# A change to a kernel

A Trainium2 kernel in raw Bass. Each change is traced through the code before it is run; then its result is given, and at the end why.

## The inputs

The reference program's inputs, by name, type and shape:

~~~text
x: float32 [128, 32, 128]
ctx_1024: float32 [128, 257, 128]
mask_1x1xSxS2_ik0: int32 [1, 1, 32, 257]
L0_xattn_Wq: float32 [128, 128]
L0_xattn_bq: float32 [128]
L0_xattn_Wk: float32 [128, 128]
L0_xattn_bk: float32 [128]
L0_xattn_Wv: float32 [128, 128]
L0_xattn_bv: float32 [128]
L0_xattn_Wo: float32 [128, 128]
L0_xattn_bo: float32 [128]
L0_attn_u_w: float32 [128, 384]
L0_attn_u_b: float32 [384]
L0_attn_v_w: float32 [128, 384]
L0_attn_v_b: float32 [384]
L0_attn_o_w: float32 [384, 128]
L0_attn_o_b: float32 [128]
L0_attn_pos_w: float32 [1, 64]
L0_attn_pos_b: float32 [64]
L0_attn_lw0: float32 [64, 64]
L0_attn_lb0: float32 [64]
L0_attn_lw1: float32 [64, 64]
L0_attn_lb1: float32 [64]
L0_attn_lw2: float32 [64, 64]
L0_attn_lb2: float32 [64]
L0_attn_out_w: float32 [64, 384]
L0_attn_out_b: float32 [384]
L0_ffn_gate_weight: float32 [8, 128]
L0_ffn_w_gate: float32 [8, 64, 128]
L0_ffn_w_up: float32 [8, 64, 128]
L0_ffn_w_down: float32 [8, 128, 64]
L0_ffn_ws_gate: float32 [128, 128]
L0_ffn_ws_up: float32 [128, 128]
L0_ffn_ws_down: float32 [128, 128]
L1_xattn_Wq: float32 [128, 128]
L1_xattn_bq: float32 [128]
L1_xattn_Wk: float32 [128, 128]
L1_xattn_bk: float32 [128]
L1_attn_W_in: float32 [512, 128]
L1_attn_conv_w: float32 [256, 1, 4]
L1_attn_conv_b: float32 [256]
L1_attn_W_x: float32 [33, 256]
L1_attn_W_dt: float32 [256, 1]
L1_attn_b_dt: float32 [256]
L1_attn_A_log: float32 [16]
L1_attn_D_param: float32 [256]
L1_attn_W_out: float32 [128, 256]
L1_attn_ln_g: float32 [256]
L1_attn_ln_b: float32 [256]
L1_ffn_P_w: float32 [64, 128]
L1_ffn_U1: float32 [12, 64]
L1_ffn_U2: float32 [12, 64]
L1_ffn_U3: float32 [12, 64]
L1_ffn_W1: float32 [12, 128, 128]
L1_ffn_W2: float32 [12, 128, 128]
L1_ffn_b2: float32 [12, 128]
~~~

## The kernel

This version passes the check below. Parts that the changes do not touch are left out, as marked.

~~~python
import numpy as np
from contextlib import ExitStack
import concourse.bass as bass
import concourse.mybir as mybir
F32 = mybir.dt.float32
BF16 = mybir.dt.bfloat16
I32 = mybir.dt.int32
ALU = mybir.AluOpType
ACT = mybir.ActivationFunctionType
AX = mybir.AxisListType
P = 128
NB, S, D = 128, 32, 128
S2 = 257
BT = P // S
T = NB // BT
BANK = 512
EPS = 1e-5
XH, XD = 16, 8
CH = 4
# ... lines 20 to 24 left out
    def sem(name):
        g.sems.append(nc.alloc_semaphore(f"{prefix}_{name}"))
        return g.sems[-1]
# ... lines 28 to 33 left out
    def sb(name, shape, dt=F32):
        return ctx.enter_context(nc.sbuf_tensor(f"{prefix}_{name}", shape, dt))
# ... lines 36 to 40 left out
        sem = sem_maker(nc, g, "ld")
        x_in, stats_done = sem("x_in"), sem("stats_done")
        block = ctx.enter_context(nc.Block())
        @block.sync
        def _(sp):
            sp.dma_start(g.x[:, :, :], g.dram["x"].rearrange("(t b) s d -> (b s) t d", b=BT)).then_inc(x_in, 16)
            sp.dma_start(g.ident[:, :], g.dram["c_ident"]).then_inc(x_in, 16)
            sp.wait_ge(x_in, 32)
        @block.vector
        def _(dve):
            dve.wait_ge(x_in, 32)
            with dve.Fori(0, T) as t:
                nc.vector.bn_stats(g.bn[:, t, :], g.x[:, t, :]).then_inc(stats_done, 1)
            dve.wait_ge(stats_done, T)
def norm_coefficients(nc, g, act, dve, step, w, width=D):
# ... lines 56 to 73 left out
def stage_cross0(nc, g):
    scale = 1.0 / float(np.sqrt(XD))
    with ExitStack() as ctx:
        sem = sem_maker(nc, g, "x0")
        sb, ps = tensor_makers(nc, ctx, "x0")
        w_qkv = sb("w_qkv", [P, 3, D])
        w_o = sb("w_o", [P, D])
        w_om = sb("w_om", [P, CH, D])
        cols = sb("cols", [P, 3])
# ... lines 83 to 92 left out
        ctx_t = [sb(f"ctx_t{p}", [P, BT * S2]) for p in range(2)]
# ... lines 94 to 97 left out
        kT = [sb(f"kT{p}", [P, BT * S2]) for p in range(2)]
# ... lines 99 to 108 left out
        ctx_last = sb("ctx_last", [P, BT, CH])
        rsum_b = sb("rsum_b", [P, BT * CH, S])
        lnw = sb("lnw", [P, 4, T])
# ... lines 112 to 114 left out
        m_ps = ps("m_ps", [P, BANK])
        w_in, mask_in = sem("w_in"), sem("mask_in")
        ctx_in = [sem(f"ctx_in{p}") for p in range(2)]
        one_ready = sem("one_ready")
        prep_dve, prep_pe, ln_step = sem("prep_dve"), sem("prep_pe"), sem("ln_step")
        xn_ready, xnT_psum, xnT_sb = sem("xn_ready"), sem("xnT_psum"), sem("xnT_sb")
        qT_psum, q_sb, qblk_sb = sem("qT_psum"), sem("q_sb"), sem("qblk_sb")
        k_psum, k_sb = sem("k_psum"), sem("k_sb")
        tails_psum, tails_sb = sem("tails_psum"), sem("tails_sb")
        v_psum, v_sb = sem("v_psum"), sem("v_sb")
# ... lines 125 to 128 left out
        ctx_last_sb, rsum_b_sb = sem("ctx_last_sb"), sem("rsum_b_sb")
        o_done, o_sb, on_sb = sem("o_done"), sem("o_sb"), sem("on_sb")
        biased = sem("biased")
        out_psum, x_sb, stats_sb = sem("out_psum"), sem("x_sb"), sem("stats_sb")
        block = ctx.enter_context(nc.Block())
# ... lines 134 to 146 left out
            def load(t, p):
                sp.dma_start(ctx_t[p][:, :].rearrange("d (b k) -> d b k", b=BT),
                             g.dram["ctxT"][bass.ds(t * BT, BT)].rearrange("b d k -> d b k")).then_inc(ctx_in[p], 16)
# ... lines 150 to 199 left out
        def _(pe):
            mm, tr = nc.tensor.matmul, nc.tensor.transpose
            def fill_xnT(t):
                pe.wait_ge(xn_ready, t + 1)
                tr(m_ps[:, 0:P], xn[:, :], g.ident[:, :]).then_inc(xnT_psum, 1)
            def fill_qT(t):
                pe.wait_ge(xnT_sb, t + 1)
# ... lines 207 to 225 stand in the diff
                    ins = mm(m_ps[:, j * D:(j + 1) * D], ctx_t[p][:, b * S2 + k * P:b * S2 + k * P + P],
                             w_qkv[:, 2, :], start=True, stop=True)
                ins.then_inc(v_psum, 1)
# ... lines 229 to 235 stand in the diff
                    mm(s_ps[u % 2][:, j, 0:S2], qblk[p][:, c * P:(c + 1) * P], kT[p][:, b * S2:(b + 1) * S2],
# ... lines 237 to 248 left out
                ins.then_inc(pT_psum, 1)
# ... lines 250 to 255 stand in the diff
                    for j in range(2):
# ... lines 257 to 279 left out
            def tile(t, p, prev, nxt):
                for u in range(UN):
# ... lines 282 to 289 left out
                        turn(t, p, u - 1)
# ... lines 291 to 296 stand in the diff
                            fill_ptail(1 - p)
                    if u == 1 and prev:
# ... lines 299 to 303 left out
                    if u == 3:
                        if prev:
# ... lines 306 to 311 stand in the diff
                        pe.wait_ge(q_sb, t + 2)
                        fill_k(t + 1, 1 - p, 0)
# ... lines 314 to 320 stand in the diff
            pe.wait_ge(prep_dve, 8)
            mm(m_ps[:, 0:D], bv_b[:, :], w_o[:, :], start=True, stop=True).then_inc(prep_pe, 1)
# ... lines 323 to 332 stand in the diff
            with pe.Fori(0, T // 2 - 1) as i:
# ... lines 334 to 364 left out
            def tile(t, p, prev, nxt):
                for u in range(UN):
                    exps(t, p, u)
                    if u == 1 and prev:
                        copy_o(t - 1)
                    if u in (4, 5) and nxt:
                        copy_k(t + 1, 1 - p, u - 4)
                    if u in (6, 7) and nxt:
                        copy_v(t + 1, 1 - p, u - 6)
# ... lines 374 to 386 left out
        def _(dve):
            vec = nc.vector
            def norm(t):
                vec.tensor_scalar(xn[:, :], g.x[:, t, :], g.rstd[:, bass.ds(t, 1)], g.shift[:, bass.ds(t, 1)],
                                  ALU.mult, ALU.add).then_inc(xn_ready, 1)
# ... lines 392 to 394 left out
            def copy_q(t):
                if not (isinstance(t, int) and t == 0):
                    dve.wait_ge(qblk_sb, t)
                dve.wait_ge(qT_psum, t + 1)
# ... lines 399 to 407 stand in the diff
                dve.wait_ge(scores_psum, t * UN + u + 1)
                vec.tensor_reduce(neg_max[p][:, 2 * u:2 * u + 2], s_ps[u % 2][:, :, 0:S2], AX.X, ALU.max,
# ... lines 410 to 436 left out
            def tile(t, p, prev, nxt):
                if nxt:
                    norm(t + 1)
                for u in range(UN):
# ... lines 441 to 452 left out
                            recip(t - 1, 1 - p)
                    if u == 2 and prev:
# ... lines 455 to 469 stand in the diff
            vec.tensor_tensor(w_om[:, :, :], w_o[:, :].unsqueeze(1).to_broadcast([P, CH, D]),
                              headmask[:, :].unsqueeze(2).to_broadcast([P, CH, D]), ALU.mult).then_inc(prep_dve, 1)
# ... lines 472 to 479 left out
            norm(0)
            dve.wait_ge(prep_pe, 1)
            vec.tensor_tensor(out_bias[:, :], m_ps[:, 0:D], bo_b[:, :], ALU.add).then_inc(prep_dve, 1)
            copy_xnT(0)
            copy_q(0)
            copy_tails(0, 0)
            tile(0, 0, False, True)
            with dve.Fori(0, T // 2 - 1) as i:
# ... lines 488 to 497 left out
def split_row(vec, dve, done, base, src, masks, work, out):
    hi, rest, f = work
    n = [base]
    def run(ins):
        ins.then_inc(done, 1)
        n[0] += 1
        dve.wait_ge(done, n[0])
    run(vec.tensor_copy(hi, src))
    run(vec.tensor_tensor(rest, src, hi, ALU.subtract))
    run(vec.tensor_scalar(f, hi, masks[:, 0:1], None, ALU.mult))
    run(vec.tensor_copy(hi, rest))
    run(vec.tensor_tensor(rest, rest, hi, ALU.subtract))
    run(vec.scalar_tensor_tensor(f, hi, masks[:, 1:2], f, ALU.mult, ALU.add))
    run(vec.tensor_copy(hi, rest))
    run(vec.scalar_tensor_tensor(f, hi, masks[:, 2:3], f, ALU.mult, ALU.add))
    run(vec.tensor_copy(out, f))
    return n[0]
E1 = 3 * D
R0 = 64
CB = E1 // P
SRMS_EPS = 1e-8
GAMMA = 0.99
def stage_mixer0(nc, g):
    with ExitStack() as ctx:
        sem = sem_maker(nc, g, "m0")
        sb, ps = tensor_makers(nc, ctx, "m0")
        w_uv = sb("w_uv", [P, 2, E1])
# ... lines 525 to 533 stand in the diff
        cdft = sb("cdft", [S, 3, P])
# ... lines 535 to 543 left out
        lnw = sb("lnw", [P, 4, T])
# ... lines 545 to 548 left out
        gated, gT = sb("gated", [P, E1]), sb("gT", [P, E1])
        m_ps = ps("m_ps", [P, BANK])
        t_ps = ps("t_ps", [P, BANK])
        uv_ps = [ps(f"uv_ps{n}", [P, BANK]) for n in range(2)]
        f_ps = [ps(f"f_ps{n}", [P, BANK]) for n in range(3)]
        y_ps = ps("y_ps", [P, BANK])
        w_in, line, ln_step, ready, bias_step = sem("w_in"), sem("line"), sem("ln_step"), sem("ready"), sem("bias_step")
        xn_ready, xnT_psum, xnT_sb = sem("xn_ready"), sem("xnT_psum"), sem("xnT_sb")
# ... lines 557 to 562 stand in the diff
            return g.dram[name].rearrange("(a n) -> a n", a=1)
        @block.sync
        def _(sp):
            def load(dst, src):
                sp.dma_start(dst, src).then_inc(w_in, 16)
            load(w_uv[:, 0, :], g.dram["L0_attn_u_w"])
            load(w_uv[:, 1, :], g.dram["L0_attn_v_w"])
# ... lines 570 to 576 stand in the diff
            load(cdft[:, :, :], g.dram["c_cdft"])
            load(pos[:, :], g.dram["c_pos"])
            load(pos_w[:, 0, :], g.dram["L0_attn_pos_w"])
            load(pos_w[:, 1, :], row("L0_attn_pos_b"))
            for n in range(3):
                load(lw[:, n, :], g.dram[f"L0_attn_lw{n}"])
            load(lb[:, :, :].rearrange("a n r -> a (n r)"), g.dram["c_lb"])
            load(out_w[:, :], g.dram["L0_attn_out_w"])
            load(out_b[:, :], row("L0_attn_out_b"))
        ROUND = 8
        @block.tensor
# ... lines 588 to 594 stand in the diff
                width = R0 if n < 4 else E1
# ... lines 596 to 598 left out
                mm(m_ps[0:S, 0:width], ones1[:, 0:S], bias, start=False, stop=True).then_inc(line, 1)
# ... lines 600 to 606 left out
            pe.wait_ge(bias_step, 9)
            def turn_xn(t):
                pe.wait_ge(xn_ready, t + 1)
                tr(m_ps[:, 0:P], xn[:, :], g.ident[:, :]).then_inc(xnT_psum, 1)
            def uv(t):
# ... lines 612 to 618 stand in the diff
# ... lines 619 to 631 left out
# ... lines 632 to 639 stand in the diff
                if nxt:
                    turn_xn(t + 1)
                transform(t)
                if nxt:
                    pe.wait_ge(u_sb, t + 1)
                    uv(t + 1)
                if prev:
                    if nxt:
                        pe.wait_ge(xnT_sb, t + 2)
                    project(t - 1)
                back(t)
                turn_gated(t)
# ... lines 652 to 662 left out
        def _(act):
# ... lines 664 to 673 left out
            def copy_gT(t):
                act.wait_ge(gT_psum, t + 1)
                nc.scalar.activation(gT[:, :], t_ps[:, 0:E1], ACT.Copy).then_inc(gT_sb, 1)
# ... lines 677 to 683 left out
# ... lines 684 to 694 stand in the diff
                dve.wait_ge(line, k + 3)
                vec.tensor_scalar(rr[:, n, 1:2], rr[:, n, 0:1], SRMS_EPS, None, ALU.add).then_inc(line, 1)
# ... lines 697 to 703 left out
            vec.tensor_copy(coef[:, :], m_ps[0:S, 0:E1]).then_inc(line, 1)
            dve.wait_ge(line, 4 * ROUND + 3)
            for n in range(3):
# ... lines 707 to 713 stand in the diff
# ... lines 714 to 716 left out
            def products(t):
                dve.wait_ge(sums_psum, t + 1)
                for n in range(3):
                    vec.tensor_tensor(prod[:, n, :], f_ps[n][:, 0:E1], mult[:, n, :], ALU.mult).then_inc(prod_sb, 1)
            def gate(t, p):
                dve.wait_ge(y_psum, t + 1)
# ... lines 723 to 728 stand in the diff
            def tile(t, p, prev, nxt):
                if nxt:
                    copy_xnT(t + 1)
                products(t)
                if nxt and not (isinstance(t, int) and t == T - 2):
                    norm(t + 2)
                if prev:
                    add_out(t - 1)
                gate(t, p)
# ... lines 738 to 750 left out
GT = 4
NG = T // GT
TOK = GT * P
NE, EI = 8, 64
RC = NE * EI // P
# ... lines 756 to 774 left out
    run(vec.tensor_copy(parts[0], hi), last=False)
    run(vec.tensor_tensor(rest, value, hi, ALU.subtract))
    run(vec.tensor_copy(hi, rest))
    run(vec.tensor_copy(parts[1], hi), last=False)
    run(vec.tensor_tensor(parts[2], rest, hi, ALU.subtract))
def stage_experts0(nc, g):
    with ExitStack() as ctx:
        sem = sem_maker(nc, g, "e0")
# ... lines 783 to 789 stand in the diff
        scores = sb("scores", [P, GT, NE + 8 - TOP0])
        r = {"sorted": sb("sorted", [P, GT, 8]), "taken": sb("taken", [P, GT, 8]),
             "marked": sb("marked", [P, GT, NE + 8 - TOP0]), "sel": sb("sel", [P, GT, NE])[:, :, :]}
# ... lines 793 to 799 stand in the diff
        g_ps = [ps(f"g_ps{p}", [P, BANK]) for p in range(2)]
        u_ps = [ps(f"u_ps{p}", [P, BANK]) for p in range(2)]
        w_ps = [ps(f"w_ps{p}", [P, BANK]) for p in range(2)]
        o_ps = ps("o_ps", [P, BANK])
        w_in, ln_step, pads = sem("w_in"), sem("ln_step"), sem("pads")
        xn_ready, xT_psum, xT_sb = sem("xn_ready"), sem("xT_psum"), sem("xT_sb")
        logits_psum, scores_sb, route = sem("logits_psum"), sem("scores_sb"), sem("route")
        wT_psum, wT_sb = sem("wT_psum"), sem("wT_sb")
# ... lines 808 to 810 left out
        N_LOADS = 5
        ROUTE_STEPS = 2 * GT + 13
        block = ctx.enter_context(nc.Block())
        @block.sync
        def _(sp):
            sp.dma_start(w_g[:, :, :].rearrange("p h n -> p (h n)"), g.dram["L0_gate_T"]).then_inc(w_in, 16)
            sp.dma_start(w_u[:, :, :].rearrange("p h n -> p (h n)"), g.dram["L0_up_T"]).then_inc(w_in, 16)
            sp.dma_start(w_d[:, :, :], g.dram["L0_down_T"].rearrange("(h p) n -> p h n", p=P)).then_inc(w_in, 16)
            sp.dma_start(w_r[:, :], g.dram["L0_ffn_gate_weight_T"]).then_inc(w_in, 16)
            sp.dma_start(spread[:, :, :].rearrange("r h n -> r (h n)"), g.dram["c_spread0"]).then_inc(w_in, 16)
# ... lines 821 to 901 left out
        def _(dve):
# ... lines 903 to 911 left out
            def routing(n):
# ... lines 913 to 928 left out
# ... lines 929 to 935 stand in the diff
                wait(dve, down, n * HC + h - 1)
                first = vec.tensor_tensor(hid[b][:, :], gate[b][:, :], u_ps[b][:, :], ALU.mult)
                if h < RC:
                    first.then_inc(mid_sb, 1)
                    dve.wait_ge(mid_sb, n * RC + h + 1)
                    vec.tensor_tensor(hid[b][:, :], hid[b][:, :], w_ps[b][:, :], ALU.mult).then_inc(hid_sb, 1)
# ... lines 942 to 950 left out
            def group(n, p, prev, nxt):
                for h in range(HC):
# ... lines 953 to 962 left out
                    if nxt and h == 4:
# ... lines 964 to 971 stand in the diff
# ... lines 972 to 991 left out
def stage_cross1(nc, g):
    inv = 1.0 / 32.0
    with ExitStack() as ctx:
        sem = sem_maker(nc, g, "x1")
        sb, ps = tensor_makers(nc, ctx, "x1")
        w_q, w_k = sb("w_q", [P, D]), sb("w_k", [P, D])
        cols = sb("cols", [P, 2])
        lnw = sb("lnw", [P, 4, T])
        ctx_t = [sb(f"ctx_t{p}", [P, BT, S2]) for p in range(2)]
# ... lines 1001 to 1012 left out
        w_in, ln_step = sem("w_in"), sem("ln_step")
        ctxT_in, ctx_in = ([sem(f"{n}{p}") for p in range(2)] for n in ("ctxT_in", "ctx_in"))
        xn_ready, xT_psum, xT_sb, q_psum, q_sb = (sem(n) for n in ("xn_ready", "xT_psum", "xT_sb", "q_psum", "q_sb"))
# ... lines 1016 to 1018 left out
        block = ctx.enter_context(nc.Block())
        W_LOADS = 4
# ... lines 1021 to 1095 left out
        def _(act):
            def step(t, p):
                o = 1 - p
                if inside(t + 2):
                    act.wait_ge(q_psum, t + 3)
                    nc.scalar.activation(qT[p][:, :], q_ps[:, 0:P], ACT.Identity, bias=cols[:, 0:1]).then_inc(q_sb, 1)
                if inside(t + 3):
                    act.wait_ge(xT_psum, t + 4)
                    nc.scalar.activation(xnT[o][:, :], x_ps[:, 0:P], ACT.Copy).then_inc(xT_sb, 1)
                if inside(t):
                    act.wait_ge(bias_sb, t + 1)
                    nc.scalar.activation(probs[p][:, :], s_ps[p][:, 0:S2], ACT.Exp, scale=inv, bias=bias[:, p:p + 1],
                                         accum_out=sums[:, p:p + 1]).then_inc(exp_sb, 1)
            norm_coefficients(nc, g, act, None, ln_step, lnw)
            act.wait_ge(w_in, 16 * W_LOADS)
            pipeline(act, step, 3, 0)
# ... lines 1112 to 1149 left out
DI, NS, TAPS = 256, 16, 4
DB = DI // P
# ... lines 1152 to 1156 left out
LN_Q = 4
def stage_scan1(nc, g):
    with ExitStack() as ctx:
        sb = tensor_makers(nc, ctx, "sc")[0]
# ... lines 1161 to 1166 left out
def scan_inputs(nc, g, uz, dt, xd):
    with ExitStack() as ctx:
        sem = sem_maker(nc, g, "si")
        sb, ps = tensor_makers(nc, ctx, "si")
        w_in_T = sb("w_in_T", [P, 2 * DI])
        taps = sb("taps", [P, TAPS, DI])
        w_c = sb("w_c", [P, TAPS, DI])
# ... lines 1174 to 1181 stand in the diff
        u = [sb(f"u{p}", [P, 2 * DI]) for p in range(2)]
        uT = [sb(f"uT{p}", [P, DI]) for p in range(2)]
# ... lines 1184 to 1190 stand in the diff
        block = ctx.enter_context(nc.Block())
        W_LOADS = 7
# ... lines 1193 to 1207 stand in the diff
            def step(t, p):
                if inside(t + 2):
                    pe.wait_ge(xn_ready, t + 3)
                    wait(pe, xT_sb, t + 2)
                    tr(x_ps[:, 0:P], xn[p % 2][:, :], g.ident[:, :]).then_inc(xT_psum, 1)
                if inside(t + 1):
                    pe.wait_ge(xT_sb, t + 2)
                    wait(pe, u_sb, t)
                    out = c_ps[(p + 1) % 2]
# ... lines 1217 to 1223 stand in the diff
                    pe.wait_ge(u_sb, t + 1)
# ... lines 1225 to 1228 left out
                if inside(t - 1):
                    pe.wait_ge(uT_sb, t)
                    wait(pe, xd_sb, t - 1)
# ... lines 1232 to 1238 stand in the diff
            def step(t, p):
# ... lines 1240 to 1242 left out
                    nc.scalar.activation(u[(p + 1) % 2][:, :], c_ps[(p + 1) % 2][:, :], ACT.Silu).then_inc(u_sb, 1)
# ... lines 1244 to 1249 stand in the diff
            for q in range(LN_Q):
# ... lines 1251 to 1261 left out
        def _(pool):
            def keep(t, p):
                pool.wait_ge(u_sb, t + 1)
                pool.sem_inc(waited, 1)
                nc.gpsimd.tensor_copy(uz[:, t, :], u[p][:, :]).then_inc(uz_sb, 1)
            with pool.Fori(0, T // 2) as i:
                keep(i * 2, 0)
                keep(i * 2 + 1, 1)
            pool.wait_ge(uz_sb, T)
        @block.vector
        def _(dve):
            vec = nc.vector
            def step(t, p):
                if inside(t + 3):
                    wait(dve, xT_psum, t + 2)
                    vec.tensor_scalar(xn[(p + 1) % 2][:, :], g.x[:, t + 3, :], g.rstd[:, bass.ds(t + 3, 1)],
                                      g.shift[:, bass.ds(t + 3, 1)], ALU.mult, ALU.add).then_inc(xn_ready, 1)
                if inside(t):
                    dve.wait_ge(uT_psum, t + 1)
                    vec.tensor_copy(uT[p % 2][:, :], u_ps[:, 0:DI]).then_inc(uT_sb, 1)
                if inside(t - 1):
                    dve.wait_ge(xd_psum, t)
                    vec.tensor_copy(xd[:, t - 1, :], d_ps[:, 0:XW]).then_inc(xd_sb, 1)
# ... lines 1285 to 1300 stand in the diff
                dve.wait_ge(ln_sb, q + 1)
                vec.scalar_tensor_tensor(dt[:, s, :], dt[:, s, :], 0.0, soft[:, s, :], ALU.max, ALU.add).then_inc(soft_sb, 1)
                dve.wait_ge(soft_sb, q + 1)
                vec.tensor_scalar(dt[:, s, :], dt[:, s, :], 1e-4, 10.0, ALU.max, ALU.min).then_inc(clip_sb, 1)
            dve.wait_ge(clip_sb, LN_Q)
def scan_states(nc, g, uz, dt, xd):
    with ExitStack() as ctx:
        sem = sem_maker(nc, g, "ss")
        sb, ps = tensor_makers(nc, ctx, "ss")
# ... lines 1310 to 1321 left out
        block = ctx.enter_context(nc.Block())
        @block.sync
        def _(sp):
            sp.dma_start(a[:, :], g.dram["L1_attn_A_log"].rearrange("(a n) -> a n", a=1).to_broadcast([P, NS])).then_inc(a_in, 16)
        @block.gpsimd
        def _(pool):
# ... lines 1328 to 1332 left out
            def add(t, p, q):
# ... lines 1334 to 1475 left out
        def _(pe):
            def unit(t, p, q):
                pe.wait_ge(h_sb, t * NQ + q + 1)
                pe.wait_ge(diag_sb, t * NQ + q + 1)
                if q == 0:
                    wait(pe, y_sb, t - 1)
                for m in range(NH):
                    ins = nc.tensor.matmul(y_ps[p][:, 0:DI], diag[q][:, m, :], h[q][:, m, :],
                                           start=(q == 0 and m == 0), stop=(q == NQ - 1 and m == NH - 1))
                ins.then_inc(y_psum, 1)
            for t in range(2):
                for q in range(NQ):
                    unit(t, t, q)
            with pe.Fori(1, T // 2) as i:
                for p in range(2):
                    for q in range(NQ):
                        unit(i * 2 + p, p, q)
# ... lines 1493 to 1495 left out
        sem = sem_maker(nc, g, "so")
        sb, ps = tensor_makers(nc, ctx, "so")
        ln_g, ln_b, d_p = sb("ln_g", [P, DI]), sb("ln_b", [P, DI]), sb("d_p", [P, DI])
        w_o = sb("w_o", [P, DB, D])
        lnw = sb("lnw", [P, 4, T])
# ... lines 1501 to 1505 left out
        w_in, stats, ln_step = sem("w_in"), sem("stats"), sem("ln_step")
        du_sb, skip_sb, yn_sb, mul_sb, add_sb, v_sb = (sem(n) for n in ("du_sb", "skip_sb", "yn_sb", "mul_sb", "add_sb", "v_sb"))
        vT_psum, vT_sb, o_psum, x_sb, moments = (sem(n) for n in ("vT_psum", "vT_sb", "o_psum", "x_sb", "moments"))
        block = ctx.enter_context(nc.Block())
        W_LOADS = 4
# ... lines 1511 to 1513 left out
        def _(sp):
            for dst, name in ((ln_g, "ln_g"), (ln_b, "ln_b"), (d_p, "D_param")):
                row = g.dram[f"L1_attn_{name}"].rearrange("(a n) -> a n", a=1)
                sp.dma_start(dst[:, :], row.to_broadcast([P, DI])).then_inc(w_in, 16)
            sp.dma_start(w_o[:, :, :], g.dram["L1_attn_W_out_T"].rearrange("(c p) n -> p c n", p=P)).then_inc(w_in, 16)
        @block.gpsimd
        def _(pool):
            def skips(n, p):
                wait(pool, add_sb, n - 1)
                nc.gpsimd.tensor_tensor(skip[p][:, :, :], uz[:, bass.ds(n * LN_Q, LN_Q), 0:DI], every(d_p), ALU.mult).then_inc(du_sb, 1)
                pool.wait_ge(du_sb, n + 1)
                nc.gpsimd.tensor_tensor(skip[p][:, :, :], skip[p][:, :, :], every(ln_b), ALU.add).then_inc(skip_sb, 1)
            pool.wait_ge(w_in, 16 * W_LOADS)
            skips(0, 0)
            skips(1, 1)
            with pool.Fori(1, NGS // 2) as i:
                skips(i * 2, 0)
                skips(i * 2 + 1, 1)
# ... lines 1532 to 1571 left out
        def _(act):
            norm_coefficients(nc, g, act, None, ln_step, lnw, DI)
            def copy(n, p):
                act.wait_ge(vT_psum, n + 1)
                for b in range(2):
                    nc.scalar.activation(vT[p][:, b, :], t_ps[:, b, :], ACT.Copy).then_inc(vT_sb, 1)
            with act.Fori(0, NGS // 2) as i:
                copy(i * 2, 0)
                copy(i * 2 + 1, 1)
# ... lines 1581 to 1610 left out
ME, MA = 12, 64
NR, TOP1 = 3, 3
MC = 2 * ME
def stage_experts1(nc, g):
    with ExitStack() as ctx:
        sem = sem_maker(nc, g, "e1")
# ... lines 1617 to 1624 stand in the diff
        xaT = sb("xaT", [MA, TOK])
# ... lines 1626 to 1629 left out
        ez, total, weight = sb("ez", [P, rows, ME]), sb("total", [P, rows]), sb("weight", [P, GT, NR, ME])
# ... lines 1631 to 1637 stand in the diff
        w_ps = [ps(f"w_ps{p}", [P, BANK]) for p in range(2)]
        h_ps, y_ps, o_ps = ps("h_ps", [P, BANK]), ps("y_ps", [P, BANK]), ps("o_ps", [P, BANK])
        w_in, ln_step, ready = sem("w_in"), sem("ln_step"), sem("ready")
        xn_ready, xT_psum, xT_sb, xa_psum, xa_sb = (sem(n) for n in ("xn_ready", "xT_psum", "xT_sb", "xa_psum", "xa_sb"))
        z_psum, route, exp_sb, waited = (sem(n) for n in ("z_psum", "route", "exp_sb", "waited"))
# ... lines 1643 to 1649 stand in the diff
        @block.sync
# ... lines 1651 to 1661 stand in the diff
            sp.wait_ge(x_out, 16 * NG)
        @block.tensor
        def _(pe):
            mm, tr = nc.tensor.matmul, nc.tensor.transpose
            def turn_x(n):
                pe.wait_ge(xn_ready, n * GT + GT)
# ... lines 1668 to 1685 left out
            def spread_weight(n, p, j):
# ... lines 1687 to 1694 stand in the diff
                if j == 0:
                    wait(pe, h_sb, n)
                mm([h_ps, y_ps][j // ME][:, :], w[:, j, :], scaled[j % 2][:, :], start=(j == 0),
                   stop=(j == ME - 1 or j == MC - 1)).then_inc(product, 1)
            def bias(n, p):
                wait(pe, y_sb, n)
                mm(y_ps[:, :], b2[:, :], w3T[p][:, :], start=True, stop=False).then_inc(b2_done, 1)
# ... lines 1702 to 1766 left out
        def _(dve):
# ... lines 1768 to 1803 left out
# ... lines 1804 to 1810 stand in the diff
                    dve.wait_ge(h_sb, n + 1)
                wait(dve, product, n * MC + j - 1)
                src = xnT[p] if j < ME else hT
                vec.tensor_tensor(scaled[j % 2][:, :], src[:, :], w_ps[j % 2][:, :], ALU.mult).then_inc(scaled_sb, 1)
# ... lines 1815 to 1818 left out
            def group(n, p, prev, nxt):
                for j in range(MC):
# ... lines 1821 to 1829 left out
                    if nxt and j == 15:
# ... lines 1831 to 1841 stand in the diff
# ... lines 1842 to 1851 left out
def build(nc, dram, out):
    with ExitStack() as ctx:
        g = Ctx()
        g.dram = dram
        g.out = out
        g.sems = []
        g.x_mid = nc.dram_tensor("x_mid", (NB, S, D), F32).ap()
        sb = tensor_makers(nc, ctx, "all")[0]
        g.x = sb("x", [P, T, D])
        g.bn = sb("bn", [P, T, 6])
# ... lines 1862 to 1875 left out
def shape_constants():
# ... lines 1877 to 1890 left out
    mults = three(re, re + im, im - re, 1.0) * GAMMA ** np.arange(S)
# ... lines 1892 to 1904 stand in the diff
        "c_headmask16": (p[:, None] // XD == np.arange(XH)).astype(np.float32),
# ... lines 1906 to 1908 left out
def kernel(**inputs):
# ... lines 1910 to 1931 left out
    dram = {k: nc.dram_tensor(k, v.shape, mybir.dt.from_np(v.dtype), kind="ExternalInput").ap()
# ... lines 1933 to 1936 left out
~~~

## The check

Each version is built for the chip and then run in the instruction-level simulator with its race detector on. The run must end, and the outputs must be finite and agree with the reference within bounds. A version can fail by a data race, a semaphore race, a deadlock, NaN or inf, wrong values, a read of memory that it has not written, or a refusal by the build. The simulator fills memory that was never written with NaN and refuses most reads of bytes that still belong to an earlier tile.

## Change 1, to the kernel above

~~~diff
--- before.py
+++ after.py
@@ -207,19 +207,18 @@
                 mm(m_ps[:, P:2 * P], w_qkv[:, 0, :], xnT[:, :], start=True, stop=True).then_inc(qT_psum, 1)
             def fill_k(t, p, n):
                 if n == 0:
-                    pe.wait_ge(ctx_in[p], (t - p) * 8 + 16)
+                    pe.wait_ge(tails_sb, t * 2 + 2)
                 else:
                     pe.wait_ge(k_sb, t * 2 + n)
                 mm(m_ps[:, :], w_qkv[:, 1, :], ctx_t[p][:, n * BANK:(n + 1) * BANK], start=True, stop=True).then_inc(k_psum, 1)
             def fill_tails(t, p):
+                pe.wait_ge(ctx_in[p], (t - p) * 8 + 16)
+                mm(m_ps[:, 2 * P:2 * P + BT], w_qkv[:, 1, :], ctx_t[p][:, 2 * BANK:BT * S2], start=True, stop=True)
+                pe.wait_ge(ctx_last_sb, t + 1)
+                mm(m_ps[0:BT * CH, 3 * P:4 * P], ctx_last[:, :, :], w_qkv[:, 2, :], start=True, stop=True).then_inc(tails_psum, 1)
+            def fill_v(t, p, n):
                 pe.wait_ge(k_sb, t * 2 + 2)
-                mm(m_ps[:, 0:BT], w_qkv[:, 1, :], ctx_t[p][:, 2 * BANK:BT * S2], start=True, stop=True)
-                pe.wait_ge(ctx_last_sb, t + 1)
-                mm(m_ps[0:BT * CH, P:2 * P], ctx_last[:, :, :], w_qkv[:, 2, :], start=True, stop=True).then_inc(tails_psum, 1)
-            def fill_v(t, p, n):
-                if n == 0:
-                    pe.wait_ge(tails_sb, t * 2 + 2)
-                else:
+                if n == 1:
                     pe.wait_ge(v_sb, t * 2 + 1)
                 for j in range(4):
                     b, k = 2 * n + j // 2, j % 2
@@ -229,7 +228,8 @@
             def scores(t, p, u):
                 if u == 0:
                     pe.wait_ge(qblk_sb, t + 1)
-                    pe.wait_ge(v_sb, t * 2 + 2)
+                    pe.wait_ge(tails_sb, t * 2 + 2)
+                    pe.wait_ge(k_sb, t * 2 + 2)
                 b = u // 2
                 for j in range(2):
                     c = b * CH + 2 * (u % 2) + j
@@ -250,6 +250,8 @@
             def attend(t, p, u):
                 pe.wait_ge(pT_sb, t * UN + u + 1)
                 b = u // 2
+                if u == 0:
+                    pe.wait_ge(v_sb, t * 2 + 2)
                 if u == 0 and not (isinstance(t, int) and t == 0):
                     pe.wait_ge(o_sb, t)
                 for k in range(2):
@@ -291,6 +293,7 @@
                     if u >= 2:
                         attend(t, p, u - 2)
                     if u == 0:
+                        pe.wait_ge(v_sb, t * 2 + 2)
                         if nxt:
                             fill_xnT(t + 1)
                         if prev:
@@ -306,6 +309,7 @@
                             fill_out(t - 1)
                         if nxt:
                             fill_qT(t + 1)
+                            fill_tails(t + 1, 1 - p)
                     if u == 4 and nxt:
                         if prev:
                             pe.wait_ge(x_sb, t)
@@ -314,7 +318,6 @@
                     if u == 5 and nxt:
                         fill_k(t + 1, 1 - p, 1)
                     if u == 6 and nxt:
-                        fill_tails(t + 1, 1 - p)
                         fill_v(t + 1, 1 - p, 0)
                     if u == 7 and nxt:
                         fill_v(t + 1, 1 - p, 1)
@@ -323,10 +326,10 @@
             pe.wait_ge(prep_dve, 9)
             fill_xnT(0)
             fill_qT(0)
+            fill_tails(0, 0)
             pe.wait_ge(q_sb, 1)
             fill_k(0, 0, 0)
             fill_k(0, 0, 1)
-            fill_tails(0, 0)
             fill_v(0, 0, 0)
             fill_v(0, 0, 1)
             tile(0, 0, False, True)
@@ -399,9 +402,9 @@
                 vec.tensor_scalar(qT[:, :], m_ps[:, P:2 * P], cols[:, 0:1], None, ALU.add).then_inc(q_sb, 1)
             def copy_tails(t, p):
                 dve.wait_ge(tails_psum, t + 1)
-                vec.tensor_scalar(kT[p][:, 2 * BANK:BT * S2], m_ps[:, 0:BT], cols[:, 1:2], None, ALU.add).then_inc(tails_sb, 1)
+                vec.tensor_scalar(kT[p][:, 2 * BANK:BT * S2], m_ps[:, 2 * P:2 * P + BT], cols[:, 1:2], None, ALU.add).then_inc(tails_sb, 1)
                 vec.tensor_tensor(v_tail[p][0:BT * CH, :].rearrange("r (c e) -> r c e", c=CH),
-                                  m_ps[0:BT * CH, P:2 * P].rearrange("r (c e) -> r c e", c=CH),
+                                  m_ps[0:BT * CH, 3 * P:4 * P].rearrange("r (c e) -> r c e", c=CH),
                                   tailmask[:, 1, :].unsqueeze(2).to_broadcast([BT * CH, CH, S]),
                                   ALU.mult).then_inc(tails_sb, 1)
             def maxes(t, p, u):
@@ -455,15 +458,14 @@
                         normalise(t - 1)
                     if u == 3:
                         if nxt and prev:
-                            dve.wait_ge(qT_psum, t + 2)
+                            dve.wait_ge(tails_psum, t + 2)
                         if prev:
                             add_out(t - 1)
                         if nxt:
                             copy_q(t + 1)
+                            copy_tails(t + 1, 1 - p)
                     if u == 5 and prev:
                         moments(t - 1)
-                    if u == 6 and nxt:
-                        copy_tails(t + 1, 1 - p)
             norm_coefficients(nc, g, None, dve, ln_step, lnw)
             dve.wait_ge(w_in, 16 * 12)
             vec.tensor_copy(bv_b[:, :], cols[:, 2:3].to_broadcast([P, P])).then_inc(prep_dve, 1)
@@ -525,9 +527,9 @@
         w_o = sb("w_o", [P, CB, D])
         uvb3 = sb("uvb3", [3, 2 * E1])
         b_hi, b_rest, b_f = sb("b_hi", [3, 2 * E1], BF16), sb("b_rest", [3, 2 * E1]), sb("b_f", [3, 2 * E1])
-        uvb = sb("uvb", [3, 2 * E1], BF16)
-        ob = sb("ob", [1, D])
-        ones3, ones1 = sb("ones3", [3, P], BF16), sb("ones1", [1, P])
+        uvb = sb("uvb", [P, 2 * E1], BF16)
+        ob = sb("ob", [P, D])
+        ones, ones1 = sb("ones", [P, P], BF16), sb("ones1", [1, P])
         rowmask = sb("rowmask", [3, 3])
         dft = sb("dft", [P, 3, P])
         idft = sb("idft", [P, 3, P])
@@ -557,6 +559,7 @@
         uv_psum, v_sb, u_sb = sem("uv_psum"), sem("v_sb"), sem("u_sb")
         sums_psum, prod_sb, y_psum, gated_sb = sem("sums_psum"), sem("prod_sb"), sem("y_psum"), sem("gated_sb")
         gT_psum, gT_sb, out_psum, x_sb, stats_sb = sem("gT_psum"), sem("gT_sb"), sem("out_psum"), sem("x_sb"), sem("stats_sb")
+        biased = sem("biased")
         N_LOADS = 19
         block = ctx.enter_context(nc.Block())
         def row(name):
@@ -570,7 +573,7 @@
             load(w_o[:, :, :], g.dram["L0_attn_o_w"].rearrange("(c p) n -> p c n", p=P))
             load(uvb3[:, 0:E1], row("L0_attn_u_b").to_broadcast([3, E1]))
             load(uvb3[:, E1:2 * E1], row("L0_attn_v_b").to_broadcast([3, E1]))
-            load(ob[:, :], row("L0_attn_o_b"))
+            load(ob[:, :], row("L0_attn_o_b").to_broadcast([P, D]))
             load(rowmask[:, :], g.dram["c_rowmask"])
             load(dft[:, :, :], g.dram["c_dft"])
             load(idft[:, :, :], g.dram["c_idft"])
@@ -588,7 +591,7 @@
         def _(pe):
             mm, tr = nc.tensor.matmul, nc.tensor.transpose
             pe.wait_ge(w_in, 16 * N_LOADS)
-            pe.wait_ge(ready, 2)
+            pe.wait_ge(ready, 3)
             for n in range(5):
                 if n:
                     pe.wait_ge(line, n * ROUND)
@@ -612,7 +615,7 @@
                 pe.wait_ge(xnT_sb, t + 1)
                 for n in range(2):
                     mm(uv_ps[n][:, 0:E1], xnT[:, :], w_uv[:, n, :], start=True, stop=False)
-                    ins = mm(uv_ps[n][:, 0:E1], ones3[:, :], uvb[:, n * E1:(n + 1) * E1], start=False, stop=True)
+                    ins = mm(uv_ps[n][:, 0:E1], ones[:, :], uvb[:, n * E1:(n + 1) * E1], start=False, stop=True)
                 ins.then_inc(uv_psum, 1)
             def transform(t):
                 pe.wait_ge(v_sb, t + 1)
@@ -632,8 +635,8 @@
             def project(t):
                 pe.wait_ge(gT_sb, t + 1)
                 for c in range(CB):
-                    mm(m_ps[:, 0:D], gT[:, c * P:(c + 1) * P], w_o[:, c, :], start=(c == 0), stop=False)
-                mm(m_ps[:, 0:D], ones1[:, :], ob[:, :], start=False, stop=True).then_inc(out_psum, 1)
+                    ins = mm(m_ps[:, 0:D], gT[:, c * P:(c + 1) * P], w_o[:, c, :], start=(c == 0), stop=(c == CB - 1))
+                ins.then_inc(out_psum, 1)
             def tile(t, prev, nxt):
                 if prev and not (isinstance(t, int) and t == 1):
                     pe.wait_ge(x_sb, t - 1)
@@ -684,11 +687,18 @@
             silus(T - 1, 1)
             copy_gT(T - 2)
             copy_gT(T - 1)
+        @block.gpsimd
+        def _(pool):
+            pool.wait_ge(w_in, 16 * N_LOADS)
+            with pool.Fori(0, T) as t:
+                pool.wait_ge(xn_ready, t + 1)
+                nc.gpsimd.tensor_tensor(g.x[:, t, :], g.x[:, t, :], ob[:, :], ALU.add).then_inc(biased, 1)
         @block.vector
         def _(dve):
             vec = nc.vector
             vec.memset(ones1[:, :], 1.0).then_inc(ready, 1)
-            vec.memset(ones3[:, :], 1.0).then_inc(ready, 1)
+            vec.memset(ones[:, :], 1.0).then_inc(ready, 1)
+            vec.memset(uvb[:, :], 0.0).then_inc(ready, 1)
             norm_coefficients(nc, g, None, dve, ln_step, lnw)
             for n in range(4):
                 k = n * ROUND
@@ -707,7 +717,8 @@
                 ins = vec.tensor_copy(mult[:, n, :], f_ps[n][:, 0:E1])
             ins.then_inc(line, 1)
             dve.wait_ge(w_in, 16 * N_LOADS)
-            split_row(vec, dve, bias_step, 0, uvb3[:, :], rowmask, (b_hi[:, :], b_rest[:, :], b_f[:, :]), uvb[:, :])
+            dve.wait_ge(ready, 3)
+            split_row(vec, dve, bias_step, 0, uvb3[:, :], rowmask, (b_hi[:, :], b_rest[:, :], b_f[:, :]), uvb[0:3, :])
             def norm(t):
                 vec.tensor_scalar(xn[:, :], g.x[:, t, :], g.rstd[:, bass.ds(t, 1)], g.shift[:, bass.ds(t, 1)],
                                   ALU.mult, ALU.add).then_inc(xn_ready, 1)
@@ -723,6 +734,7 @@
                 vec.tensor_tensor(gated[:, :], u[p][:, :], y_ps[:, 0:E1], ALU.mult).then_inc(gated_sb, 1)
             def add_out(t):
                 dve.wait_ge(out_psum, t + 1)
+                dve.wait_ge(biased, t + 1)
                 vec.tensor_tensor(g.x[:, t, :], g.x[:, t, :], m_ps[:, 0:D], ALU.add).then_inc(x_sb, 1)
                 dve.wait_ge(x_sb, t + 1)
                 vec.bn_stats(g.bn[:, t, :], g.x[:, t, :]).then_inc(stats_sb, 1)
@@ -783,7 +795,7 @@
         sb, ps = tensor_makers(nc, ctx, "e0")
         w_g, w_u, w_d = sb("w_g", [P, HC, P]), sb("w_u", [P, HC, P]), sb("w_d", [P, HC, D])
         w_r = sb("w_r", [P, NE])
-        spread = sb("spread", [3 * NE, RC, P], BF16)
+        spread = sb("spread", [P, RC, P], BF16)
         lnw = sb("lnw", [P, 4, T])
         xn = sb("xn", [P, GT, D])
         xnT = [sb(f"xnT{p}", [P, TOK]) for p in range(2)]
@@ -793,7 +805,7 @@
         total, weight = sb("total", [P, GT]), sb("weight", [P, GT, NE])
         part_hi, part_rest = sb("part_hi", [P, GT, NE], BF16), sb("part_rest", [P, GT, NE])
         parts = sb("parts", [P, GT, 3 * NE])
-        weightT = [sb(f"weightT{p}", [3 * NE, TOK], BF16) for p in range(2)]
+        weightT = [sb(f"weightT{p}", [P, TOK], BF16) for p in range(2)]
         gate = [sb(f"gate{p}", [P, TOK]) for p in range(2)]
         hid = [sb(f"hid{p}", [P, TOK]) for p in range(2)]
         m_ps = ps("m_ps", [P, BANK])
@@ -929,7 +941,7 @@
                 assert done[0] == ROUTE_STEPS
             def copy_weights(n, p):
                 dve.wait_ge(wT_psum, n + 1)
-                vec.tensor_copy(weightT[p][:, :], m_ps[0:3 * NE, :]).then_inc(wT_sb, 1)
+                vec.tensor_copy(weightT[p][0:3 * NE, :], m_ps[0:3 * NE, :]).then_inc(wT_sb, 1)
             def hidden(n, p, h):
                 b = (p + h) % 2
                 dve.wait_ge(gate_sb, n * HC + h + 1)
@@ -964,8 +976,10 @@
                         copy_weights(n + 1, 1 - p)
             vec.memset(scores[:, :, NE:], PAD).then_inc(pads, 1)
             vec.memset(r["taken"][:, :, TOP0:], PAD).then_inc(pads, 1)
+            for p in range(2):
+                vec.memset(weightT[p][:, :], 0.0).then_inc(pads, 1)
             norm_coefficients(nc, g, None, dve, ln_step, lnw)
-            dve.wait_ge(pads, 2)
+            dve.wait_ge(pads, 4)
             norm(0)
             copy_xT(0, 0)
             routing(0)
@@ -1174,8 +1188,8 @@
         w_x = sb("w_x", [P, DB, XW])
         w_dt, b_dt = sb("w_dt", [P, DI]), sb("b_dt", [P, DI])
         cb3, c_rest, c_f = sb("cb3", [3, DI]), sb("c_rest", [3, DI]), sb("c_f", [3, DI])
-        c_hi, cb = sb("c_hi", [3, DI], BF16), sb("cb", [3, DI], BF16)
-        ones3, rowmask = sb("ones3", [3, P], BF16), sb("rowmask", [3, 3])
+        c_hi, cb = sb("c_hi", [3, DI], BF16), sb("cb", [P, DI], BF16)
+        ones, rowmask = sb("ones", [P, P], BF16), sb("rowmask", [3, 3])
         lnw = sb("lnw", [P, 4, T])
         xn = [sb(f"xn{p}", [P, D]) for p in range(2)]
         xnT = [sb(f"xnT{p}", [P, P]) for p in range(TAPS)]
@@ -1184,7 +1198,8 @@
         soft = sb("soft", [P, T, DI])
         x_ps, c_ps, u_ps, d_ps = (ps(n, [P, BANK]) for n in ("x_ps", "c_ps", "u_ps", "d_ps"))
         c_ps = [c_ps, ps("c_ps1", [P, BANK])]
-        x_in, w_in, stats, ln_step, prep = (sem(n) for n in ("x_in", "w_in", "stats", "ln_step", "prep"))
+        x_in = [sem(f"x_in{q}") for q in range(LN_Q)]
+        w_in, stats, ln_step, prep = (sem(n) for n in ("w_in", "stats", "ln_step", "prep"))
         xn_ready, xT_psum, xT_sb, conv_psum, u_sb = (sem(n) for n in ("xn_ready", "xT_psum", "xT_sb", "conv_psum", "u_sb"))
         uz_sb, uT_psum, uT_sb, xd_psum, xd_sb, dt_sb = (sem(n) for n in ("uz_sb", "uT_psum", "uT_sb", "xd_psum", "xd_sb", "dt_sb"))
         waited, abs_sb, exp_sb, ln_sb, soft_sb, clip_sb = (sem(n) for n in ("waited", "abs_sb", "exp_sb", "ln_sb", "soft_sb", "clip_sb"))
@@ -1193,15 +1208,9 @@
         QT = T // LN_Q
         @block.sync
         def _(sp):
-            sp.dma_start(g.x[:, :, :], g.x_mid).then_inc(x_in, 16)
-            sp.dma_start(w_in_T[:, :], g.dram["L1_attn_W_in_T"]).then_inc(w_in, 16)
-            sp.dma_start(taps[:, :, :].rearrange("p k e -> p (k e)"),
-                         g.dram["L1_conv_T"].to_broadcast([P, TAPS * DI])).then_inc(w_in, 16)
-            sp.dma_start(w_x[:, :, :], g.dram["L1_attn_W_x_T"].rearrange("(c p) n -> p c n", p=P)).then_inc(w_in, 16)
-            sp.dma_start(w_dt[:, :], g.dram["L1_attn_W_dt_T"].to_broadcast([P, DI])).then_inc(w_in, 16)
-            sp.dma_start(b_dt[:, :], g.dram["L1_attn_b_dt"].rearrange("(a n) -> a n", a=1).to_broadcast([P, DI])).then_inc(w_in, 16)
-            sp.dma_start(cb3[:, :], g.dram["L1_attn_conv_b"].rearrange("(a n) -> a n", a=1).to_broadcast([3, DI])).then_inc(w_in, 16)
-            sp.dma_start(rowmask[:, :], g.dram["c_rowmask"]).then_inc(w_in, 16)
+            for q in range(LN_Q):
+                t = slice(q * QT, (q + 1) * QT)
+                sp.dma_start(g.x[:, t, :], g.x_mid[:, t, :]).then_inc(x_in[q], 16)
         @block.tensor
         def _(pe):
             mm, tr = nc.tensor.matmul, nc.tensor.transpose
@@ -1217,7 +1226,7 @@
                     for j in range(TAPS):
                         if inside(t + 1 - j):
                             mm(out[:, 0:DI], xnT[(p + 1 - j) % TAPS][:, :], w_c[:, TAPS - 1 - j, :], start=(j == 0), stop=False)
-                    mm(out[:, 0:DI], ones3[:, :], cb[:, :], start=False, stop=True)
+                    mm(out[:, 0:DI], ones[:, :], cb[:, :], start=False, stop=True)
                     mm(out[:, DI:2 * DI], xnT[(p + 1) % TAPS][:, :], w_in_T[:, DI:2 * DI], start=True, stop=True)\
                       .then_inc(conv_psum, 1)
                 if inside(t):
@@ -1232,7 +1241,7 @@
                     for c in range(DB):
                         ins = mm(d_ps[:, 0:XW], uT[(p + 1) % 2][:, c * P:(c + 1) * P], w_x[:, c, :], start=(c == 0), stop=(c == DB - 1))
                     ins.then_inc(xd_psum, 1)
-            pe.wait_ge(prep, TAPS + 1 + 9)
+            pe.wait_ge(prep, TAPS + 2 + 9)
             pipeline(pe, step, 2, 1, TAPS)
         @block.scalar
         def _(act):
@@ -1244,6 +1253,14 @@
                 if inside(t + 2):
                     act.wait_ge(xT_psum, t + 3)
                     nc.scalar.activation(xnT[(p + 2) % TAPS][:, :], x_ps[:, 0:P], ACT.Copy).then_inc(xT_sb, 1)
+            nc.scalar.dma_start(w_in_T[:, :], g.dram["L1_attn_W_in_T"]).then_inc(w_in, 16)
+            nc.scalar.dma_start(taps[:, :, :].rearrange("p k e -> p (k e)"),
+                         g.dram["L1_conv_T"].to_broadcast([P, TAPS * DI])).then_inc(w_in, 16)
+            nc.scalar.dma_start(w_x[:, :, :], g.dram["L1_attn_W_x_T"].rearrange("(c p) n -> p c n", p=P)).then_inc(w_in, 16)
+            nc.scalar.dma_start(w_dt[:, :], g.dram["L1_attn_W_dt_T"].to_broadcast([P, DI])).then_inc(w_in, 16)
+            nc.scalar.dma_start(b_dt[:, :], g.dram["L1_attn_b_dt"].rearrange("(a n) -> a n", a=1).to_broadcast([P, DI])).then_inc(w_in, 16)
+            nc.scalar.dma_start(cb3[:, :], g.dram["L1_attn_conv_b"].rearrange("(a n) -> a n", a=1).to_broadcast([3, DI])).then_inc(w_in, 16)
+            nc.scalar.dma_start(rowmask[:, :], g.dram["c_rowmask"]).then_inc(w_in, 16)
             norm_coefficients(nc, g, act, None, ln_step, lnw)
             pipeline(act, step, 2, 1, TAPS)
             act.wait_ge(dt_sb, T)
@@ -1285,16 +1302,19 @@
                     dve.wait_ge(xd_sb, t)
                     vec.scalar_tensor_tensor(dt[:, t - 1, :], w_dt[:, :], xd[:, t - 1, 0:1], b_dt[:, :],
                                              ALU.mult, ALU.add).then_inc(dt_sb, 1)
-            dve.wait_ge(x_in, 16)
-            with dve.Fori(0, T) as t:
-                vec.bn_stats(g.bn[:, t, :], g.x[:, t, :]).then_inc(stats, 1)
-            dve.wait_ge(stats, T)
-            norm_coefficients(nc, g, None, dve, ln_step, lnw)
+            vec.memset(ones[:, :], 1.0).then_inc(prep, 1)
+            vec.memset(cb[:, :], 0.0).then_inc(prep, 1)
             dve.wait_ge(w_in, 16 * W_LOADS)
             for k in range(TAPS):
                 vec.tensor_tensor(w_c[:, k, :], w_in_T[:, 0:DI], taps[:, k, :], ALU.mult).then_inc(prep, 1)
-            vec.memset(ones3[:, :], 1.0).then_inc(prep, 1)
-            split_row(vec, dve, prep, TAPS + 1, cb3[:, :], rowmask, (c_hi[:, :], c_rest[:, :], c_f[:, :]), cb[:, :])
+            dve.wait_ge(prep, 2)
+            split_row(vec, dve, prep, TAPS + 2, cb3[:, :], rowmask, (c_hi[:, :], c_rest[:, :], c_f[:, :]), cb[0:3, :])
+            for q in range(LN_Q):
+                dve.wait_ge(x_in[q], 16)
+                with dve.Fori(q * QT, (q + 1) * QT) as t:
+                    vec.bn_stats(g.bn[:, t, :], g.x[:, t, :]).then_inc(stats, 1)
+            dve.wait_ge(stats, T)
+            norm_coefficients(nc, g, None, dve, ln_step, lnw)
             pipeline(dve, step, 3, 1, TAPS)
             for q in range(LN_Q):
                 s = slice(q * QT, (q + 1) * QT)
@@ -1617,8 +1637,8 @@
         sb, ps = tensor_makers(nc, ctx, "e1")
         w_a, w_z = sb("w_a", [P, MA]), sb("w_z", [MA, NR * ME])
         w = sb("w", [P, MC, P])
-        b2 = sb("b2", [ME, D])
-        spread = sb("spread", [100, ME, P], BF16)
+        b2 = sb("b2", [P, D])
+        spread = sb("spread", [P, MC, P], BF16)
         lnw = sb("lnw", [P, 4, T])
         xn = sb("xn", [P, GT, D])
         xnT = [sb(f"xnT{p}", [P, TOK]) for p in range(2)]
@@ -1631,7 +1651,7 @@
         part_hi, part_rest = sb("part_hi", [P, GT, 2, ME], BF16), sb("part_rest", [P, GT, 2, ME])
         parts = sb("parts", [P, GT, 2, 64])
         wT = [sb(f"wT{p}", [P, TOK], BF16) for p in range(2)]
-        w3T = [sb(f"w3T{p}", [ME, TOK]) for p in range(2)]
+        w3T = [sb(f"w3T{p}", [P, TOK]) for p in range(2)]
         scaled = [sb(f"scaled{p}", [P, TOK]) for p in range(2)]
         hT, yT = sb("hT", [P, TOK]), sb("yT", [P, TOK])
         m_ps, n_ps = ps("m_ps", [P, BANK]), ps("n_ps", [P, BANK])
@@ -1643,7 +1663,7 @@
         wT_psum, wT_sb = sem("wT_psum"), sem("wT_sb")
         w_psum, scaled_sb, product, h_sb, y_sb = (sem(n) for n in ("w_psum", "scaled_sb", "product", "h_sb", "y_sb"))
         b2_done, o_psum, x_sb, x_out = (sem(n) for n in ("b2_done", "o_psum", "x_sb", "x_out"))
-        W_LOADS = 7
+        W_LOADS = 6
         TOP_STEPS = 2 * rows + 3
         ROUTE_STEPS = TOP_STEPS + 1 + 4 + 6
         block = ctx.enter_context(nc.Block())
@@ -1651,11 +1671,11 @@
         def _(sp):
             sp.dma_start(w_a[:, :], g.dram["L1_ffn_P_w_T"]).then_inc(w_in, 16)
             sp.dma_start(w_z[:, :], g.dram["L1_U_T"]).then_inc(w_in, 16)
-            sp.dma_start(spread[0:3 * ME, :, :].rearrange("r e n -> r (e n)"), g.dram["c_spread1"]).then_inc(w_in, 16)
-            sp.dma_start(spread[64:64 + 3 * ME, :, :].rearrange("r e n -> r (e n)"), g.dram["c_spread1"]).then_inc(w_in, 16)
+            sp.dma_start(spread[:, :, :].rearrange("r e n -> r (e n)"), g.dram["c_spread1"]).then_inc(w_in, 16)
             sp.dma_start(w[:, 0:ME, :], g.dram["L1_W1_T"]).then_inc(w_in, 16)
             sp.dma_start(w[:, ME:MC, :], g.dram["L1_W2_T"]).then_inc(w_in, 16)
-            sp.dma_start(b2[:, :], g.dram["L1_ffn_b2"]).then_inc(w_in, 16)
+            sp.wait_ge(ready, 1)
+            sp.dma_start(b2[0:ME, :], g.dram["L1_ffn_b2"]).then_inc(w_in, 16)
             with sp.Fori(0, NG) as n:
                 sp.wait_ge(x_sb, n + 1)
                 sp.dma_start(g.out[:, bass.ds(n * GT, GT), :], g.x[:, bass.ds(n * GT, GT), :]).then_inc(x_out, 16)
@@ -1687,8 +1707,7 @@
                 if j == 0:
                     pe.wait_ge(wT_sb, n * 2 + 2)
                 wait(pe, scaled_sb, n * MC + j - 1)
-                q = 64 * (j // ME)
-                mm(w_ps[j % 2][:, :], spread[q:q + 3 * ME, j % ME, :], wT[p][q:q + 3 * ME, :], start=True, stop=True)\
+                mm(w_ps[j % 2][:, :], spread[:, j, :], wT[p][:, :], start=True, stop=True)\
                   .then_inc(w_psum, 1)
             def expert(n, j):
                 pe.wait_ge(scaled_sb, n * MC + j + 1)
@@ -1804,7 +1823,7 @@
             def copy_weights(n, p):
                 dve.wait_ge(wT_psum, n + 1)
                 vec.tensor_copy(wT[p][:, :], m_ps[:, :]).then_inc(wT_sb, 1)
-                vec.tensor_copy(w3T[p][:, :], n_ps[0:ME, :]).then_inc(wT_sb, 1)
+                vec.tensor_copy(w3T[p][0:ME, :], n_ps[0:ME, :]).then_inc(wT_sb, 1)
             def scale(n, p, j):
                 dve.wait_ge(w_psum, n * MC + j + 1)
                 if j == ME:
@@ -1831,11 +1850,13 @@
                         routing_weights(n + 1)
                     if nxt and j == 20:
                         copy_weights(n + 1, 1 - p)
+            for rows128 in (b2, w3T[0], w3T[1]):
+                vec.memset(rows128[:, :], 0.0).then_inc(ready, 1)
             vec.memset(z[:, :, ME:], PAD).then_inc(ready, 1)
             vec.memset(r["taken"][:, :, TOP1:], PAD).then_inc(ready, 1)
             vec.memset(parts[:, :, :, :], 0.0).then_inc(ready, 1)
             norm_coefficients(nc, g, None, dve, ln_step, lnw)
-            dve.wait_ge(ready, 3)
+            dve.wait_ge(ready, 6)
             norm(0)
             copy_xT(0, 0)
             routing_top(0)
@@ -1892,13 +1913,17 @@
     backs = three(re + im, -re, im, -0.5) / S
     eye = np.eye(BT)
     bfloat16 = np.dtype("bfloat16")
+    spread0, spread1 = np.zeros((P, RC * P)), np.zeros((P, MC * P))
+    spread0[0:3 * NE] = np.tile(np.repeat(np.eye(NE), EI, axis=1), (3, 1))
+    for n in range(2):
+        spread1[64 * n:64 * n + 3 * ME, n * ME * P:(n + 1) * ME * P] = np.tile(np.repeat(np.eye(ME), P, axis=1), (3, 1))
     return {
         "c_dft": np.einsum("ab,mkn->anmbk", eye, sums).reshape(P, 3, P).astype(np.float32),
         "c_idft": np.einsum("ab,mkn->akmbn", eye, backs).reshape(P, 3, P).astype(np.float32),
         "c_cdft": np.tile(mults.transpose(2, 0, 1)[:, :, None, :], (1, 1, BT, 1)).reshape(S, 3, P).astype(np.float32),
         "c_pos": np.arange(S, dtype=np.float32)[None, :],
-        "c_spread0": np.tile(np.repeat(np.eye(NE), EI, axis=1), (3, 1)).astype(bfloat16),
-        "c_spread1": np.tile(np.repeat(np.eye(ME), P, axis=1), (3, 1)).astype(bfloat16),
+        "c_spread0": spread0.astype(bfloat16),
+        "c_spread1": spread1.astype(bfloat16),
         "c_rowmask": np.eye(3, dtype=np.float32),
         "c_ident": np.eye(P, dtype=np.float32),
         "c_headmask": (p[:, None] // XD % CH == np.arange(CH)).astype(np.float32),
~~~

### Trace

1. Hunks in order.
- cross0, PE: `fill_tails` moves to u == 3 after `fill_qT`, writes `m_ps[:, 256:260]` and `m_ps[0:16, 384:512]`, and takes the `ctx_in` wait. `fill_k(0)` waits `tails_sb`; `fill_v` waits `k_sb`; `scores` waits `tails_sb`, `k_sb`; `v_sb` waits move to `attend` and to u == 0.
- cross0, DVE: `copy_tails` reads the new columns at u == 3; the wait before `add_out` becomes `tails_psum`.
- mixer0: `uvb`, `ones`, `ob` grow to 128 partitions; the output bias moves to a new GpSimd loop on `g.x`; semaphore `biased`; `ready` counts 3.
- experts0: `spread`, `weightT` padded to 128 rows; `pads` counts 4.
- scan_inputs: `cb`, `ones` padded; `x_in` split in four; weight loads move to the ScalarE queue; `prep` recounted.
- experts1: `b2`, `w3T`, `spread` padded; `W_LOADS` 6; `ready` counts 6; SP waits `ready` 1.
- Constants: `spread0`, `spread1` zero-padded.

2. cross0 shapes. BT = 4, T = 32, BT*S2 = 1028, so the tail is columns 1024:1028, four wide, matching `m_ps[:, 2 * P:2 * P + BT]`. `m_ps` is [128, 512] fp32, one bank. The Trainium skill, PSUM — Partial Sum Buffer, states that two engines on one bank and quadrant collide even on disjoint columns. So every PE write to `m_ps` must be kept apart from every DVE or ScalarE read of it.

3. cross0 prologue, PE side.
- `fill_xnT(0)` waits `xn_ready >= 1`, writes 0:128, `xnT_psum` = 1.
- `fill_qT(0)` waits `xnT_sb >= 1`, writes 128:256, `qT_psum` = 1.
- `fill_tails(0, 0)` waits `ctx_in[0] >= (0-0)*8+16 = 16`, writes 256:260 on all 128 partitions; waits `ctx_last_sb >= 1`, writes partitions 0:16, columns 384:512, `tails_psum` = 1.
- Only after that comes `pe.wait_ge(q_sb, 1)`.

4. cross0 prologue, DVE side, unchanged: `copy_xnT(0)`, `copy_q(0)`, `copy_tails(0, 0)`. `copy_q(0)` skips the `qblk_sb` wait (t is the int 0), waits `qT_psum >= 1`, then reads `m_ps[:, P:2 * P]`. Does anything keep this read apart from the two tail matmuls? `ctx_in[0]` comes from a DMA on SP. `ctx_last_sb` covers only the second matmul, and its producer is left out. `copy_q` is printed whole and has no wait on `tails_psum`. Before the change the next PE write after `fill_qT(0)` stood behind `pe.wait_ge(q_sb, 1)`; now the first tail matmul stands in front of that wait. After `qT_psum` = 1, the DVE read of 128:256 and the PE write of 256:260 are both released. They use the same bank and all four quadrants, and no semaphore lies between them. This is an unordered PSUM bank conflict.

5. cross0 tile 0 (prev False, nxt True), u == 3. PE: `fill_qT(1)` gives `qT_psum` = 2; `fill_tails(1, 1)` waits `ctx_in[1] >= 16` and `ctx_last_sb >= 2`. DVE: `if nxt and prev` is false, so the `tails_psum` wait is skipped. `copy_q(1)` waits `qblk_sb >= 1` and `qT_psum >= 2`, then reads the bank while the tail matmuls may write it. The same conflict occurs a second time.

6. cross0 middle tile, t = 5, p = 1. DVE waits `tails_psum >= 7` before `add_out(4)`, `copy_q(6)` and `copy_tails(6, 0)`. The Trainium skill, TensorE: Matmul & The Clock Gate, states that matmuls complete in program order, so 7 covers `fill_out(4)`, `fill_qT(6)` and both tail writes. The `ctx_in[0]` value is (6-0)*8+16 = 64, the fourth load of slot 0. At u == 4, PE waits `x_sb >= 5`, `q_sb >= 7` and `tails_sb >= 14` before overwriting the whole bank. `fill_k(6, 0, 1)` waits `k_sb >= 13`; `fill_v` waits `k_sb >= 14`, then `v_sb >= 13`. At u == 0 of tile 6, `v_sb >= 14` comes before `fill_xnT(7)`. After `fill_out(4)` and up to `fill_xnT(7)`, the steady state is closed by these waits. The columns of `fill_out` and `fill_ptail` are left out. In the last tile (31, nxt False) no tails are filled.

7. mixer0.
- `ready` counts `ones1`, `ones`, `uvb` = 3. PE waits 3; DVE waits 3 before `split_row` writes `uvb[0:3, :]`, which orders that write after the memset.
- Rows 3:128 are zero, so the K = 128 matmul gives the same sum. `pe.wait_ge(bias_step, 9)` covers the write.
- The load count is unchanged, so `N_LOADS` 19 stands.
- Pool writes `g.x[:, t, :]` after `xn_ready >= t + 1`, that is after `norm(t)` read it. `add_out(t)` waits `biased >= t + 1`.
- `norm` runs up to t = 31 (tile 29 issues `norm(31)`; tile 30 skips it), so the Pool loop receives 32 increments.
- All Pool operands are in SBUF. `ones1` is still used by the coefficient matmuls.

8. experts0. `pads` counts 2 + 2 = 4, and DVE waits 4 before anything else. `copy_weights` writes rows 0:24 and increments `wT_sb`. The PE read of `weightT` is in left-out lines. `spread0` is [128, 512], matching [P, RC = 4, P].

9. scan_inputs.
- `prep` counts two memsets = 2, four `w_c` products = 6, and nine `split_row` steps = 15. PE waits TAPS + 2 + 9 = 15, and the base is 6.
- The first `run` waits 7, which needs all seven increments, so the `cb` memset is complete before `cb[0:3, :]` is written.
- Seven loads on the ScalarE queue match `W_LOADS` 7. None of them casts or transposes.
- Each quarter of `g.x` has its own semaphore, waited at 16. QT = 8, and `stats` reaches 32.
- The `ln_step` exchange inside `norm_coefficients` is left out.

10. experts1.
- Loads are `w_a`, `w_z`, `spread`, `w` twice and `b2` = 6.
- `sp.wait_ge(ready, 1)`: the first increment is the `b2` memset. All six increments come from the DVE queue, which the PSUM page of the Trainium skill describes as strict FIFO. That page does not spell out completion order for DVE, so this wait is the weaker one.
- `spread1` rows 0:36 serve j < 12 and rows 64:100 serve j >= 12, matching the old q.
- `wT` is written on all 128 rows from `m_ps`. Whether every row of `m_ps` is written by the transposes lies in left-out lines.
- Any PE wait on `ready` in this stage is also left out.

11. Weighing. The first fault met is the prologue of `stage_cross0` (step 4). The tail matmul into `m_ps` and the read in `copy_q(0)` are unordered on every schedule, and tile 0 repeats the pattern (step 5). The addresses are disjoint, so the values may come out right; the failure depends on the race detector judging PSUM by bank, which the check lists as a bank conflict. The `ready >= 1` wait and the full-row read of `wT` are only possible faults and come in the last stage. The forecast is a data race in the form of a PSUM bank conflict on `m_ps`.

Verdict before the run: it fails with a data race (chance of passing: 17 in 100).

### Result

The version failed with a data race.

~~~text
PsumBankConflict: PSUM bank conflict (core 0): DVE READ(x0_m_ps) and the earlier PE WRITE(x0_m_ps) both use PSUM bank 7, partitions 0-31, and nothing orders them: the earlier instruction is PE instruction #4 and engine DVE is only synchronized with PE instructions through #3.
Prior Instruction I-232 :  PE Matmult wait:S[x0_ctx_in0]>=16 out=[dt.float32@x0_m_ps_set+256:[[512, 128], [1, 4]]] in=[dt.float32@x0_ctx_t0_set+1024:[[1028, 128], [1, 4]], dt.float32@x0_w_qkv_set+128:[[384, 128], [1, 128]]] start_tensor_calc=True stop_tensor_calc=True tile_size=(128, 128) tile_position=(0, 0) 
Current Instruction I-1202 : DVE TensorScalarPtr wait:S[x0_qT_psum]>=1 out=[dt.float32@x0_qT_set:[[128, 128], [1, 128]]] in=[dt.float32@x0_m_ps_set+128:[[512, 128], [1, 128]], dt.float32@x0_cols_set:[[3, 128], [1, 1]]] op0=AluOpType.add reverse0=False op1=AluOpType.bypass reverse1=False apply_transpose=False is_tensor_scalar_addr=False is_scalar_tensor_tensor=False is_tensor_tensor_scan=False negate_second_output=False  update:S[x0_q_sb]++1
~~~

## Trying a fix

Step 4 found it. I-232 is the first tail matmul (+256, `x0_ctx_in0` >= 16), PE #4; I-1202 is `copy_q(0)`, reading +128 in bank 7, synchronized through #3. Step 5 has the same slip. A `tails_psum` wait inside `copy_q` mends both; waiting for `q_sb` in `fill_tails` would deadlock later tiles.

~~~diff
--- before.py
+++ after.py
@@ -400,4 +400,5 @@
                     dve.wait_ge(qblk_sb, t)
                 dve.wait_ge(qT_psum, t + 1)
+                dve.wait_ge(tails_psum, t + 1)
                 vec.tensor_scalar(qT[:, :], m_ps[:, P:2 * P], cols[:, 0:1], None, ALU.add).then_inc(q_sb, 1)
             def copy_tails(t, p):
~~~

`tails_psum` reaches t + 1 only after both tail matmuls, and the next PE write to `m_ps` waits for `q_sb` and `tails_sb`, so the bank is quiet while DVE reads it. Middle tiles already hold this wait before `add_out`. A deadlock would need the left-out producer of `ctx_last_sb` to depend on `copy_q`, which is unlikely. Faults hidden in later stages, such as the `ready` wait or left-out readers, are the larger risk. Chance of passing: 76 in 100.

The patched version passed the check.

The pass confirms that no bank conflict is left on `m_ps` in the simulator; the patched version was not run on a chip. The one added line cures the fault in the prologue and in tile 0 together, though no run showed tile 0's conflict alone. In middle tiles it repeats the wait before `add_out`. In the prologue and tile 0, `copy_q` now also waits for what the tail matmuls wait for, `ctx_in` and `ctx_last_sb`. The try's word that a deadlock could come only from the producer of `ctx_last_sb` guessed at left-out lines; the waits in front of the `ctx_in` loads are left out too.

## Why change 1 failed

The rule named in step 2 decides: two engines may not touch one bank and quadrant unordered, even on disjoint columns. Before the change, `pe.wait_ge(q_sb, 1)` stood directly after `fill_qT(0)` and protected the read in `copy_q(0)`.

A chip would be harmed when the accesses overlap: the page named in step 2 reports a collision error (status 1004) and that colliding readers mostly get wrong data.

The trace in hindsight. Step 4 decided it. Two side remarks are false, neither bearing on the cause. Step 8 says DVE waits `pads >= 4` before anything else, but `norm_coefficients` runs ahead of that wait. Step 11 says the check lists a bank conflict, but its list names only a data race. The message settles step 11's doubt: between two engines the detector judges PSUM by bank and partitions, not by address. Step 10's doubts, `sp.wait_ge(ready, 1)` and the full-row use of `wT`, stand unchanged in the patched version, which settles them for the simulator only. Step 7's count of `norm` calls, and parts of steps 6, 8, 9 and 10, rested on left-out lines.

To carry over. When a matmul that writes a PSUM bank is moved, check that each read or write of the same bank and quadrant by another engine is ordered against it by semaphores, even on disjoint columns. Check this in the prologue and in the first tile, where a condition such as `prev` skips the steady-state wait.
